# Graph network layer with normalised edge messages and gated node updates

A Trainium2 kernel in raw Bass, and a series of changes to it. Each change is traced through the code, then its result is given.

The kernel first runs 98 node groups of 512 rows, then 49 edge groups; the last node steps (98 to 103) ride inside the scalar engine's edge steps 0 to 5. The vector engine takes row statistics into `mv`, the scalar engine turns them into reciprocal standard deviations `rs` by `Ln` and `Exp`, and the tensor engine transposes rows and multiplies them into `py`. `post` on the scalar engine sums the squares of the product rows, and four-deep slots carry these values to the step that scales the rows. In the edge phase the vector engine keeps running sums of weighted messages in `acc`, which the tensor engine transposes through the one-bank PSUM tensor `pa`. Each stage has its own semaphore, counted per group, and consumers wait for the counts of the groups they need.

## The inputs

The reference program's inputs, by name, type and shape:

~~~text
x: float32 [50000, 128]
src: int32 [25000]
dst: int32 [25000]
edge_weight: float32 [25000]
L0_gnn_msg_w: float32 [256, 128]
L0_gnn_msg_b: float32 [128]
L0_gnn_msg_g: float32 [128]
L0_gnn_msg_beta: float32 [128]
L0_gnn_upd_w: float32 [256, 128]
L0_gnn_upd_b: float32 [128]
L0_gnn_upd_g: float32 [128]
L0_gnn_upd_beta: float32 [128]
L0_gnn_gate_w: float32 [128, 1]
L0_gnn_gate_b: float32 [1]
~~~

## The kernel

This version passes the check below. Parts that the changes do not touch are left out, as marked.

~~~python
from contextlib import ExitStack
import concourse.bass as bass
from concourse import mybir
N, E, H = 50000, 25000, 128
P = 128
G = 4
NG = -(-N // (P * G))
LAST_BASE = N - P * G
J = 196
EG = J // G
EPAD = P * J
FULL = E // J
REST = E - FULL * J
WIDE = 96
RING = 32
EARLY = 5
AHEAD = 7
REFILLED = 36
STAGED = 14
DIRECT = EG - STAGED
EPS = 1e-5
FAR = float(1 << 20)
TINY = 1e-30
NO_NODE = 1 << 17
EUN = 8
XS = 8
BORDERS1, VIOLATIONS, FLAG, BORDERS2, TARGETS, WEIGHTS, MATRICES, MESSAGE_W, INDICES = 3, 7, 8, 10, 11, 18, 21, 27, 37
f32, bf16, i32 = mybir.dt.float32, mybir.dt.bfloat16, mybir.dt.int32
u32, u8 = mybir.dt.uint32, mybir.dt.uint8
ALU, ACT, AX = mybir.AluOpType, mybir.ActivationFunctionType, mybir.AxisListType
class Group:
    def __init__(self, at, turn=None, un=0, bases=None):
        self.at, self.turn, self.un, self.bases = at, turn, un, bases
    def back(self, k):
        return Group(self.at - k, self.turn, self.un, self.bases)
    def times(self, c, d=0):
        return c * self.at + d if self.turn is None else self.turn * (c * self.un) + (c * self.at + d)
    def rounds(self, c, d=0, ring=4):
        a = c * (self.at // ring) + d
        return a if self.turn is None else self.turn * (c * self.un // ring) + a
class Steps:
    def __init__(self, sem, per):
        self.sem, self.per, self.eng, self.g, self.n = sem, per, None, None, 0
    def begin(self, eng, g):
        self.eng, self.g, self.n = eng, g, 0
    def mark(self, ins):
        self.n += 1
        assert self.n <= self.per
        ins.then_inc(self.sem, 1)
    def wait(self):
        self.eng.wait_ge(self.sem, self.g.times(self.per, self.n))
    def after(self, eng, g, n=None):
        eng.wait_ge(self.sem, g.times(self.per, self.per if n is None else n))
def run_steps(eng, step, n_groups, skew, lead, un, first=0, beside=None, until=None):
    turns = ((n_groups - 1 if until is None else until) - lead) // un
    stop = lead + turns * un
    for s in range(first, lead):
# ... lines 58 to 66 left out
def straight_steps(step, n_groups, skew, first, beside=None):
    for s in range(first, n_groups + skew):
        step(Group(s))
        if beside is not None and s >= n_groups:
            beside(Group(s - n_groups))
def live(g, n_groups):
    return g.turn is not None or 0 <= g.at < n_groups
def beyond(g, n):
    return g.turn is not None or g.at >= n
def build(nc, x, src, dst, edge_weight, msg_w, msg_b, msg_g, msg_beta, upd_w, upd_b, upd_g, upd_beta,
# ... lines 77 to 79 left out
    with ctx:
        def sb(name, shape, dt=f32):
            return ctx.enter_context(nc.sbuf_tensor(name, shape, dt))
        def sem(name):
            return ctx.enter_context(nc.semaphore(name))
        def sem4(name):
            return [sem(f"{name}{i}") for i in range(4)]
        sums_dram = nc.dram_tensor("running_sums", (EPAD, H), f32).ap()
        sorted_dram = nc.dram_tensor("sorted_edges", (EPAD, 4), i32).ap()
        staged_dram = nc.dram_tensor("staged_target_rows", (STAGED * P, G * H), f32).ap()
        ring = sb("ring", [P, RING * 2 * G * H])
        work = sb("work", [P, 14 * G * H])
        o = work[:, 0:4 * G * H].rearrange("p (a k h) -> p a k h", a=4, h=H)
        t_buf = work[:, 4 * G * H:8 * G * H].rearrange("p (a k h) -> p a k h", a=4, h=H)
        ht_dst = work[:, 8 * G * H:12 * G * H].rearrange("p (a f) -> p a f", a=4)
        ht_src = work[:, 12 * G * H:14 * G * H].rearrange("p (a f) -> p a f", a=2)
        bounce = [ht_src[:, i, :] for i in range(2)]
        hrow = sb("hrow", [P, 4, G, H])
        acc = sb("acc", [P, 4, G, H])
        at_ = sb("at", [P, 2, G * H])
        xload = sb("xload", [P, XS, G, H])
        junk = sb("junk", [P, 2, G, H], bf16)
        w_all = sb("w_all", [P, 4, H])
        w_u1 = sb("w_u1", [P, H + 1])
        g_msg = sb("g_msg", [P, H])
        be_msg = sb("be_msg", [P, H])
        g_upd = sb("g_upd", [P, H])
        be_upd = sb("be_upd", [P, H])
        ident = sb("ident", [P, P])
        ones = hrow[:, 0, 0, :]
        below, above = (junk[:, 0, :, :].rearrange("p k h -> p (k h)").bitcast(f32)[:, i * H:(i + 1) * H] for i in range(2))
        bias = hrow[0:1, 1:3, :, :].rearrange("p a b h -> p (a b h)")[:, 0:3 * (2 * H + 1)].rearrange(
            "p (c h) -> p c h", c=3)
        bias_sum = sb("bias_sum", [1, 2])
        bias_b = hrow[0:1, 3, :, :].rearrange("p b h -> p (b h)").bitcast(bf16)[:, 0:3 * (2 * H + 1)].rearrange(
            "p (c h) -> p c h", c=3)
        bias3 = sb("bias3", [3, 2 * H + 1], bf16)
        ones3 = sb("ones3", [3, P], bf16)
        wmean = sb("wmean", [P, 4])
        size_col = sb("size_col", [P, 1])
        st = sb("st", [P, 4, 2 * G, 6])
        mv = sb("mv", [P, 4, 16, 2])
        lnv = sb("lnv", [P, 4, 16])
        rs = sb("rs", [P, 4, 16])
        s_dif = sb("s_dif", [P, 2 * G])
        s_var = sb("s_var", [P, 2 * G])
        tail_mv = sb("tail_mv", [P, 2, 2])
        tail_st = sb("tail_st", [P, 6])
        tail_ln = sb("tail_ln", [P, 2])
        tail_rs = sb("tail_rs", [P, 2])
        tail_nb = sb("tail_nb", [P, 1])
        nb = sb("nb", [P, 4, 2 * G])
        ge = sb("ge", [P, 2, G])
        e1 = sb("e1", [P, 4, G])
        gt = sb("gt", [P, 4, G])
        omg = sb("omg", [P, 4, G])
        src_i = sb("src_i", [P, J], i32)
        cont_wb = sb("cont_wb", [P, 2 * J])
        dst_i = cont_wb[:, 0:J].bitcast(i32)
        w_f = cont_wb[:, J:2 * J]
        gidx = sb("gidx", [P, J], i32)
        sidx = sb("sidx", [P, J], i32)
        carry_m = sb("carry_m", [P, P])
        tidx = sb("tidx", [P, 3], i32)
        flag_i = sb("flag_i", [1, 1], i32)
        eps_col = sb("eps_col", [P, 1])
        prep = acc[:, :, :, :].rearrange("p a b c -> p (a b c)")
        def pre(i, n=J):
            return prep[:, i * (J + 4):i * (J + 4) + n]
        ones_j, run_f, run_b, is_last, cnt, viol, dst_f, is_first, ok = (pre(i) for i in range(9))
        cont = pre(9, J + 1)
# ... lines 151 to 158 left out
        TAIL_SLOT = EG - RING
# ... lines 160 to 168 left out
        pt = ctx.enter_context(nc.psum_tensor("pt", [P, 2, G * H], f32))
        pm = ctx.enter_context(nc.psum_tensor("pm", [P, G, H], f32))
        pa = ctx.enter_context(nc.psum_tensor("pa", [P, G * H], f32))
        py = ctx.enter_context(nc.psum_tensor("py", [P, 2, G, 2 * H], f32))
# ... lines 173 to 198 left out
        def stages(kind, names):
            return {n: Steps(sem(f"{kind}_{n}"), per) for n, per in names.items()}
        common = {
# ... lines 202 to 205 left out
            "gamma": 1, "beta": 1,
            "ln": 1, "rstd": 1,
            "h": 1,
            "ht": 1,
# ... lines 210 to 214 left out
        }
        nd = stages("node", common)
        tl = stages("tail", common)
        tl.update(stages("tail", {"msg": 1, "sum": 1, "aflip": 1, "at": 1}))
# ... lines 219 to 226 left out
                             "msg": 1,
                             "aflip": 1})
        def rows4(v):
            return v.rearrange("p (k h) -> p k h", h=H)
        def slot(g, part, n=G):
            a = (g.at % RING) * 2 * G * H + part * G * H
            return rows4(ring[:, a:a + n * H])
        def one_mark(L, eng, g, ins):
            L.begin(eng, g)
            L.mark(ins)
        def row_stats(L, g, rows, at):
            for m in range(rows.shape[1]):
                last = nc.vector.bn_stats(st[:, g.at % 4, at + m, :], rows[:, m, :])
            return last
        def aggregate(L, g, n):
            for m in range(n):
                last = nc.vector.bn_aggr(mv[:, (g.at + 1) % 4, m, :], st[:, g.at % 4, m, :])
            L.mark(last)
        def moment(L, g, n, which):
            s4 = (g.at + 1) % 4
            v = st[:, g.at % 4, 0:n, :]
            if which == 0:
                nc.vector.tensor_tensor(mv[:, s4, 0:n, 0], v[:, :, 1], v[:, :, 4], ALU.add)
                nc.vector.tensor_tensor(s_dif[:, 0:n], v[:, :, 1], v[:, :, 4], ALU.subtract)
                L.mark(nc.vector.tensor_tensor(s_var[:, 0:n], v[:, :, 2], v[:, :, 5], ALU.add))
            elif which == 1:
                L.mark(nc.vector.tensor_tensor(s_dif[:, 0:n], s_dif[:, 0:n], s_dif[:, 0:n], ALU.mult))
            else:
                L.mark(nc.vector.scalar_tensor_tensor(mv[:, s4, 0:n, 1], s_dif[:, 0:n], H / 4, s_var[:, 0:n],
                                                      ALU.mult, ALU.add))
        def logs(act, d, s, k, scale=1.0):
            one_mark(d["ln"], act, s, nc.scalar.activation(lnv[:, s.at % 4, 0:k], mv[:, s.at % 4, 0:k, 1], ACT.Ln,
                                                           bias=eps_col[:, :], scale=scale))
        def rstds(act, d, s, k):
            act.wait_ge(d["ln"].sem, s.times(1, 1))
            one_mark(d["rstd"], act, s, nc.scalar.activation(rs[:, s.at % 4, 0:k], lnv[:, s.at % 4, 0:k], ACT.Exp,
                                                             scale=-0.5))
        def minus_mean(dve, d, g, n, factor=-1.0):
            d["rstd"].after(dve, g.back(-1))
            s4 = (g.at + 1) % 4
            one_mark(d["nb"], dve, g, nc.vector.scalar_tensor_tensor(
                nb[:, s4, 0:n], mv[:, s4, 0:n, 0], factor, rs[:, s4, 0:n], ALU.mult, ALU.mult))
        def h_rows(g, dest, rows, at):
            s4 = (g.at + 1) % 4
            for m in range(rows.shape[1]):
                last = nc.scalar.activation(dest[:, m, :], rows[:, m, :], ACT.Relu, bias=nb[:, s4, at + m:at + m + 1],
                                            scale=rs[:, s4, at + m:at + m + 1])
            return last
        def squares(prod, slot, at, n=G, j=0, scale=float(H) ** -0.5):
            for k in range(n):
                last = nc.scalar.activation(junk[:, j, k, :], prod[:, k, 0:H], ACT.Square, scale=scale,
                                            accum_out=mv[:, slot, at + k, 1:2])
            return last
        def post(act, d, g, slot, at, n=G, scale=float(H) ** -0.5):
            d["upd"].after(act, g)
            squares(py[:, g.at % 2], slot, at, n, 0, scale)
            one_mark(d["post"], act, g, nc.scalar.activation(ge[:, g.at % 2, 0:n], py[:, g.at % 2, 0:n, H], ACT.Exp,
                                                             scale=-1.0))
        def gates(act, g, which):
            L, b = ed["gate"], g.at % 4
            if which == 0:
                ed["post"].after(act, g)
                L.begin(act, g)
                L.mark(nc.scalar.activation(e1[:, b, :], ge[:, g.at % 2, :], ACT.Ln, bias=1.0))
            else:
                L.wait()
                L.mark(nc.scalar.activation(gt[:, b, :], e1[:, b, :], ACT.Exp, scale=-1.0))
        def gated_relu(act, d, g, n=G, first=0, done=True):
            if first == 0:
                d["beta"].after(act, g)
            for k in range(first, n):
                last = nc.scalar.activation(t_buf[:, g.at % 4, k, :], t_buf[:, g.at % 4, k, :], ACT.Relu,
                                            scale=gt[:, g.at % 4, k:k + 1])
            if done:
                one_mark(d["relu"], act, g, last)
        def gain(dve, d, g, which, n=G):
            L, b = d["gain"], g.at % 4
            if which == 0:
                d["post"].after(dve, g)
                L.begin(dve, g)
                L.mark(nc.vector.tensor_scalar(e1[:, b, 0:n], ge[:, g.at % 2, 0:n], 1.0, None, ALU.add))
            elif which == 1:
                L.wait()
                L.mark(nc.vector.reciprocal(gt[:, b, 0:n], e1[:, b, 0:n]))
            else:
                L.wait()
                L.mark(nc.vector.tensor_scalar(omg[:, b, 0:n], gt[:, b, 0:n], -1.0, 1.0, ALU.mult, ALU.add))
        def mix_row(g, k, h, xr, dest):
            return nc.vector.scalar_tensor_tensor(dest[:, k, :], h[:, k, :], omg[:, g.at % 4, k:k + 1], xr[:, k, :],
                                                  ALU.mult, ALU.add)
        def over_rows(v, n=G):
            return v[:, :].unsqueeze(1).to_broadcast([P, n, H])
        def by_std(t, prod, slot, at, row, op=ALU.mult, n=G, before_last=None):
            for k in range(n):
                if k == n - 1 and before_last is not None:
                    before_last()
                last = nc.vector.scalar_tensor_tensor(t[:, k, :], prod[:, k, 0:H], rs[:, slot, at + k:at + k + 1],
                                                      row[:, :], ALU.mult, op)
            return last
        def beta(dve, d, g, t, by, n=G):
            d["gamma"].after(dve, g)
            one_mark(d["beta"], dve, g, nc.vector.tensor_tensor(t, t, over_rows(by, n), ALU.add))
        def final(eng, vec, d, g, dest, n=G):
            d["mix"].after(eng, g)
            d["relu"].after(eng, g)
            one_mark(d["final"], eng, g, vec.tensor_tensor(dest, dest, t_buf[:, g.at % 4, 0:n, :], ALU.add))
        block = ctx.enter_context(nc.Block(no_gpsimd_drain=True))
        @block.sync
        def _(sp):
            def edge_column(dest, a, landed, padded):
                sp.dma_start(dest[0:WIDE, :], a[0:WIDE * J].rearrange("(p j) -> p j", j=J)).then_inc(landed, 16)
                sp.wait_ge(s_memset, padded)
                sp.dma_start(dest[WIDE:FULL, :], a[WIDE * J:FULL * J].rearrange("(p j) -> p j", j=J)).then_inc(landed, 16)
                sp.dma_start(dest[FULL:FULL + 1, 0:REST], a[FULL * J:E].rearrange("(p j) -> p j", p=1)
                             ).then_inc(landed, 16)
            edge_column(dst_i, dst, s_dst, 1)
            def base(g):
                return LAST_BASE if g.turn is None and g.at == NG - 1 else g.times(P * G)
            def rows(t, g):
                b = base(g)
                v = t[b:b + P * G, :] if g.turn is None else t[bass.ds(b, P * G), :]
                return v.rearrange("(p k) h -> p k h", k=G)
            def node_step(s):
# ... lines 350 to 374 left out
            def edge_step(g):
                ed["sum"].after(sp, g)
                c = g.times(G)
                v = sums_v[:, c:c + G, :] if g.turn is None else sums_v[:, bass.ds(c, G), :]
                sp.dma_start(v, acc[:, g.at % 4]).then_inc(s_sums[g.at % 4], 16)
                i = g.at - 3 - (DIRECT - RING)
                if g.turn is None and 0 <= i < STAGED:
# ... lines 382 to 385 left out
                    if i >= 4:
                        sp.wait_ge(s_reload[i % 4], 16 * (i // 4))
                    sp.dma_start(slot(Group(q), 1), staged_dram[i * P:(i + 1) * P, :].rearrange("p (k h) -> p k h", k=G)
                                 ).then_inc(s_reload[i % 4], 16)
            run_steps(sp, edge_step, EG, 0, DIRECT - RING + 3 + STAGED, 4)
# ... lines 391 to 396 left out
        def _(pool):
            nc.gpsimd.memset(ones[:, :], 1.0)
            nc.gpsimd.memset(eps_col[:, :], EPS)
            nc.gpsimd.memset(ones3[:, :], 1.0)
            nc.gpsimd.iota(tidx[:, 2:3], [[0, 1]], base=0, channel_multiplier=J).then_inc(s_const, 1)
# ... lines 402 to 429 left out
            def gather(dest, rows, idx, s):
                pool.indirect_dma_start(out=dest, out_offset=None, in_=rows,
                                        in_offset=bass.IndirectOffsetOnAxis(ap=idx, axis=0),
                                        **(if_tail if rows is x else {})).then_inc(s, 16)
            def scatter(rows, idx, s):
                pool.indirect_dma_start(out=out, out_offset=bass.IndirectOffsetOnAxis(ap=idx, axis=0),
                                        in_=rows, in_offset=None, **if_tail).then_inc(s, 16)
            def gather_src(g, k):
                if k == 0 and g >= 4:
                    pool.wait_ge(s_gsrc[g % 4], G * 16 * (g // 4))
                c = g * G + k
                gather(slot(Group(g), 0)[:, k, :], x, src_i[:, c:c + 1], s_gsrc[g % 4])
            def gather_dst(g, k):
                if k == 0 and g >= 4:
                    pool.wait_ge(s_gdst[g % 4], G * 16 * (g // 4))
                c = g * G + k
                gather(slot(Group(g), 1)[:, k, :], x, gidx[:, c:c + 1], s_gdst[g % 4])
# ... lines 447 to 505 left out
        def _(dve):
            prep_n = [0]
            def link(ins):
                prep_n[0] += 1
                ins.then_inc(s_prep, 1)
                dve.wait_ge(s_prep, prep_n[0])
# ... lines 512 to 519 left out
            def node_rows(s):
# ... lines 521 to 524 left out
                if new:
                    dve.wait_ge(s_x[s.at % XS], s.rounds(16, 16, XS))
                    L = nd["stats"]
# ... lines 528 to 539 left out
                if fin:
# ... lines 541 to 543 left out
                    one_mark(nd["gamma"], dve, g, by_std(t_buf[:, g.at % 4], py[:, g.at % 2], s.at % 4, G, g_upd, ALU.mult, G,
                                                         L.wait if new else None))
                elif new:
                    L.wait()
# ... lines 548 to 555 left out
            def node_sum(s):
                f = s.back(6)
                if live(f, NG):
                    final(dve, nc.vector, nd, f, o[:, f.at % 4])
            def node_step(s):
                node_rows(s)
                node_sum(s)
            def border_columns():
                link(nc.vector.tensor_copy(dst_f, dst_i[:, :]))
                nc.vector.tensor_scalar(dbf, ones[:, :], dst_f[:, 0:1], None, ALU.mult)
                link(nc.vector.tensor_scalar(dbl, ones[:, :], dst_f[:, J - 1:J], None, ALU.mult))
# ... lines 567 to 581 left out
            with dve.If(unordered > 0):
                fall = [0]
                def flink(ins, n=None):
                    fall[0] += 1
                    ins.then_inc(s_fall, 1)
                    dve.wait_ge(s_fall, fall[0] if n is None else n)
                nc.vector.memset(keys[:, E:EPAD], float(NO_NODE))
                nc.vector.memset(rec[:, :], 0)
# ... lines 590 to 593 left out
                with dve.Fori(0, J) as t:
# ... lines 595 to 598 left out
                    nc.vector.scalar_tensor_tensor(scr, key_cols[:, :, bass.ds(t, 1)].rearrange("p q a -> p (q a)"), d,
                                                   above[:, :], ALU.is_equal, ALU.mult,
                                                   accum_out=col[:, 6:7]).then_inc(s_fall, 1)
                    dve.wait_ge(s_fall, t * 3 + 2)
                    nc.vector.tensor_scalar(key_cols[:, :, bass.ds(t, 1)], key_cols[:, :, bass.ds(t, 1)], 0.5, None,
# ... lines 604 to 645 left out
            link(nc.vector.tensor_tensor(bias[0:1, 2, :], bias[0:1, 1, :], bias_b[0:1, 1, :], ALU.subtract))
            nc.vector.tensor_copy(bias_b[0:1, 2, :], bias[0:1, 2, :]).then_inc(s_bsplit, 1)
            dve.wait_ge(s_bsplit, 1)
            assert prep_n[0] == WEIGHTS, prep_n
# ... lines 650 to 677 left out
            def edge_step(s, node=None):
# ... lines 679 to 685 left out
                def mix_early(upto):
                    for k in range(early, upto):
                        mix_row(g, k, h_dst[:, (g.at + NG) % XS], slot(g, 1), o[:, g.at % 4])
                    return upto
                drained = fin and s.at >= EG
# ... lines 691 to 700 left out
                if new:
                    dve.wait_ge(s_gsrc[s.at % 4], s.rounds(G * 16, G * 16))
                    L = ed["stats"]
                    row_stats(L, s, slot(s, 0), 0)
                if live(s.back(1), EG):
                    minus_mean(dve, ed, s.back(1), 2 * G, -0.5)
                q = s.back(3)
                if live(q, EG):
# ... lines 709 to 711 left out
                    one_mark(ed["gamma_m"], dve, q, by_std(acc[:, q.at % 4], pm, s.at % 4, 2 * G, be_msg, ALU.add))
                if node is not None:
                    node_rows(node)
                if fin:
                    ed["rstd"].after(dve, s)
                    one_mark(ed["gamma"], dve, g, by_std(t_buf[:, g.at % 4], py[:, g.at % 2], s.at % 4, 3 * G, g_upd))
                    beta(dve, ed, g, t_buf[:, g.at % 4], be_upd)
                if new:
                    L.begin(dve, s)
                    if s.at >= DIRECT:
                        dve.wait_ge(s_reload[(s.at - DIRECT) % 4], 16 * ((s.at - DIRECT) // 4) + 16)
                    else:
                        dve.wait_ge(s_gdst[s.at % 4], s.rounds(G * 16, G * 16))
                    L.mark(row_stats(L, s, slot(s, 1), G))
                if live(q, EG):
                    weights = cont_wb[:, q.at * 2 * G + G:(q.at + 1) * 2 * G]
                    ed["gamma_m"].after(dve, q)
                    one_mark(ed["msgw"], dve, q, nc.vector.scalar_tensor_tensor(
                        acc[:, q.at % 4], acc[:, q.at % 4], 0.0, weights.unsqueeze(2).to_broadcast([P, G, H]),
                        ALU.max, ALU.mult))
                if node is not None:
                    node_sum(node)
                if fin and not drained:
                    ed["rest"].after(dve, g)
                    if beyond(g, 4):
                        dve.wait_ge(s_scat[g.at % 4], g.rounds(16 * G))
                    else:
                        dve.wait_ge(s_st[g.at], 16 * len(range(g.at, NG, 4)))
                if summing:
                    ed["msgw"].after(dve, m)
                    before = acc[:, (m.at - 1) % 4, G - 1, :]
                    S = ed["sum"]
                    S.begin(dve, m)
                for k in range(G):
# ... lines 746 to 751 left out
                    if fin and k >= early:
                        last = mix_row(g, k, h_dst[:, (g.at + NG) % XS], slot(g, 1), o[:, g.at % 4])
                    if new and k in (0, 2):
                        L.wait()
# ... lines 756 to 761 left out
                if s.turn is None and s.at == 0:
# ... lines 763 to 765 left out
                    link(nc.vector.scalar_tensor_tensor(cnt, is_last, col[:, 13:14], cnt, ALU.mult, ALU.add))
                    nc.vector.tensor_scalar(col[:, 16:17], col[:, 10:11], float(J), None, ALU.is_equal)
                    link(nc.vector.tensor_scalar(cnt, cnt, -1.0, None, ALU.add))
                elif s.turn is None and s.at == 1:
# ... lines 770 to 781 left out
                elif s.turn is None and s.at == 3:
# ... lines 783 to 785 left out
                    nc.vector.tensor_scalar(col[:, 20:21], col[:, 19:20], -FAR, FAR, ALU.mult, ALU.add)
                    link(nc.vector.scalar_tensor_tensor(ok, dst_f, float(N), ok, ALU.is_lt, ALU.mult))
                elif s.turn is None and s.at == 4:
                    link(nc.vector.tensor_scalar(ok, ok, -FAR, FAR, ALU.mult, ALU.add))
# ... lines 790 to 799 left out
            def tail_step(s):
                L = tl["stats"]
# ... lines 802 to 820 left out
            ed["final"].after(dve, Group(EG - 1))
            dve.wait_ge(tl["rstd"].sem, 2)
            one_mark(tl["gamma"], dve, z, nc.vector.scalar_tensor_tensor(
                t_buf[:, 0, 0, :], py[:, 0, 0, 0:H], tail_rs[:, 1:2], g_upd[:, :], ALU.mult, ALU.mult))
            beta(dve, tl, z, t_buf[:, 0, 0:1], be_upd, 1)
            final(dve, nc.vector, tl, z, tail_o.unsqueeze(1), 1)
        @block.scalar
        def _(act):
            act.dma_start(w_all[:, 0:2, :], msg_w.rearrange("(a p) h -> p a h", p=P)).then_inc(s_w, 16)
            act.dma_start(w_all[:, 2:4, :], upd_w.rearrange("(a p) h -> p a h", p=P)).then_inc(s_w, 16)
            act.dma_start(bias[0:1, 0, 0:H], msg_b.rearrange("(a h) -> a h", a=1)).then_inc(s_w, 16)
            act.dma_start(bias[0:1, 0, H:2 * H], upd_b.rearrange("(a h) -> a h", a=1)).then_inc(s_w, 16)
            act.dma_start(bias[0:1, 0, 2 * H:2 * H + 1], gate_b.rearrange("(a h) -> a h", a=1)).then_inc(s_w, 16)
            act.dma_start(w_u1[:, H:H + 1], gate_w).then_inc(s_w, 16)
            for dest, a in ((g_msg, msg_g), (be_msg, msg_beta), (g_upd, upd_g), (be_upd, upd_beta)):
                act.dma_start(dest[:, :], a.partition_broadcast(P)).then_inc(s_w, 16)
            act.dma_start(size_col[:, :], msg_g.rearrange("(h a) -> h a", a=1)).then_inc(s_w, 16)
            nc.scalar.preload_act_table_set("natural_log_exp_and_others")
            act.wait_ge(s_prep, BORDERS1)
            def evacuate(d, g, dest, source, func, stage, flip):
                d[flip].after(act, g)
                one_mark(d[stage], act, g, nc.scalar.activation(dest, source, func))
            def node_step(s):
                r = s.back(6)
                if live(r, NG):
                    gated_relu(act, nd, r, 1, done=False)
                if live(s.back(1), NG):
                    nd["stats"].after(act, s.back(1))
                if live(s.back(4), NG):
                    nd["post"].after(act, s.back(4))
                logs(act, nd, s, 2 * G)
                filling = not beyond(s, 4)
                if filling:
                    rstds(act, nd, s, 2 * G)
                g = s.back(2)
                if live(g, NG):
                    evacuate(nd, g, ht_dst[:, g.at % 4, :], pt[:, g.at % 2, :], ACT.Copy, "ht", "flip")
                if not filling:
                    rstds(act, nd, s, 2 * G)
                if live(r, NG):
                    gated_relu(act, nd, r, first=1)
                node_h(s)
                node_post(s)
            def node_h(s):
                g = s.back(1)
                if live(g, NG):
                    nd["nb"].after(act, g)
                    one_mark(nd["h"], act, g, h_rows(g, hrow[:, g.at % 4], xload[:, g.at % XS], 0))
            def node_post(s):
                if live(s.back(3), NG):
                    post(act, nd, s.back(3), (s.at + 1) % 4, G)
            def edge_step(s, node=None):
                if live(s.back(1), EG):
                    ed["stats"].after(act, s.back(1))
                if live(s.back(7), EG):
                    ed["post"].after(act, s.back(7))
                if live(s.back(3), EG):
                    ed["square_m"].after(act, s.back(3))
                logs(act, ed, s, 4 * G, 1.0 / H)
                rstds(act, ed, s, 4 * G)
                if node is not None and live(node.back(4), NG):
                    if live(node.back(1), NG):
                        nd["stats"].after(act, node.back(1))
                    nd["post"].after(act, node.back(4))
                    logs(act, nd, node, 2 * G)
                    rstds(act, nd, node, 2 * G)
                g = s.back(2)
                if live(g, EG):
                    ed["flip"].after(act, g, 1)
                    if g.turn is None and g.at == 0:
                        for b in range(2):
                            act.wait_ge(s_staged[b], 16 * STAGED // 2)
                    nc.scalar.activation(ht_src[:, g.at % 2, :], pt[:, 0, :], ACT.Copy)
                    ed["flip"].after(act, g)
                    one_mark(ed["ht"], act, g, nc.scalar.activation(ht_dst[:, (g.at + NG) % 4, :], pt[:, 1, :], ACT.Copy))
                if node is not None:
                    n = node.back(2)
                    if live(n, NG):
                        evacuate(nd, n, ht_dst[:, n.at % 4, :], pt[:, n.at % 2, :], ACT.Copy, "ht", "flip")
                    if live(node.back(6), NG):
                        gated_relu(act, nd, node.back(6))
                g = s.back(5)
                if live(g, EG):
                    evacuate(ed, g, at_[:, g.at % 2, :], pa[:, :], ACT.Copy, "at", "aflip")
                if live(s.back(6), EG):
                    post(act, ed, s.back(6), (s.at + 1) % 4, 3 * G, G, 1.0)
                g = s.back(1)
                if live(g, EG):
                    ed["nb"].after(act, g)
                    H_ = ed["h"]
                    H_.begin(act, g)
                    H_.mark(h_rows(g, hrow[:, (g.at + NG) % 4], slot(g, 0), 0))
                if node is not None:
                    node_h(node)
                if live(s.back(6), EG):
                    gates(act, s.back(6), 0)
                if live(g, EG):
                    H_.mark(h_rows(g, h_dst[:, (g.at + NG) % XS], slot(g, 1), G))
                if node is not None:
                    node_post(node)
                if live(s.back(6), EG):
                    gates(act, s.back(6), 1)
# ... lines 923 to 925 left out
                if live(s.back(2), EG):
                    ed["msg"].after(act, s.back(2))
                    one_mark(ed["square_m"], act, s.back(2), squares(pm, (s.at + 1) % 4, 2 * G, G, 1, 1.0))
            run_steps(act, node_step, NG, 0, 9, 8)
            for s in range(6):
                edge_step(Group(s), Group(NG + s))
            z = Group(0)
            def tail_std(n):
                nc.scalar.activation(tail_ln[:, n:n + 1], tail_mv[:, n, 1:2], ACT.Ln, bias=eps_col[:, :]
                                     ).then_inc(tl["ln"].sem, 1)
                act.wait_ge(tl["ln"].sem, n + 1)
                nc.scalar.activation(tail_rs[:, n:n + 1], tail_ln[:, n:n + 1], ACT.Exp, scale=-0.5
                                     ).then_inc(tl["rstd"].sem, 1)
            def tail_step(s):
                if s.at == 3:
                    tl["stats"].after(act, z)
                    tail_std(0)
                elif s.at == 5:
                    tl["nb"].after(act, z)
                    one_mark(tl["h"], act, z, nc.scalar.activation(tail_h, tail_x, ACT.Relu, bias=tail_nb[:, :],
                                                                   scale=tail_rs[:, 0:1]))
            straight_steps(edge_step, EG, 7, 6, tail_step)
            evacuate(tl, z, ht_dst[:, 0, 0:H], pt[:, 0, 0:H], ACT.Copy, "ht", "flip")
            evacuate(tl, z, at_[:, 1, 0:H], pa[:, 0:H], ACT.Copy, "at", "aflip")
            tl["upd"].after(act, z)
            nc.scalar.activation(junk[:, 0, 0, :], py[:, 0, 0, 0:H], ACT.Square, scale=float(H) ** -0.5,
                                 accum_out=tail_mv[:, 1, 1:2])
            one_mark(tl["post"], act, z, nc.scalar.activation(ge[:, 0, 0:1], py[:, 0, 0:1, H], ACT.Exp, scale=-1.0))
            tl["post"].after(act, z)
            tail_std(1)
            gated_relu(act, tl, z, 1)
        @block.tensor
        def _(pe):
            def flip(dest, rows):
                for k in range(rows.shape[1]):
                    last = nc.tensor.transpose(dest[:, k * H:(k + 1) * H], rows[:, k, :], ident[:, :])
                return last
            def put_bias(dest, lo, hi):
                n = dest.shape[1]
                nc.tensor.matmul(dest, ones3[:, :], bias3[:, lo:hi].unsqueeze(1).to_broadcast([3, n, hi - lo]),
                                 start=True, stop=False)
            def spread(dest, column_spread):
                return nc.tensor.matmul(dest, column_spread, ident[:, :], start=True, stop=True)
# ... lines 969 to 976 left out
            def node_step(s):
# ... lines 978 to 982 left out
                if live(g, NG):
# ... lines 984 to 986 left out
                    for k in range(0, G, 2):
                        put_bias(py[:, g.at % 2, k:k + 2, 0:H + 1], H, 2 * H + 1)
                    for k in range(G):
                        last = nc.tensor.matmul(py[:, g.at % 2, k, 0:H + 1], ht_dst[:, g.at % 4, k * H:(k + 1) * H],
                                                w_u1[:, :], start=False, stop=k % 2 == 1)
                    one_mark(nd["upd"], pe, g, last)
            def edge_step(s):
                g = s.back(5)
                if live(g, EG):
                    ed["sum"].after(pe, g)
                    one_mark(ed["aflip"], pe, g, flip(pa[:, :], acc[:, g.at % 4]))
                g = s.back(2)
                if live(g, EG):
# ... lines 1000 to 1016 left out
                if live(g, EG):
                    if beyond(g, 2):
                        ed["gamma"].after(pe, g.back(2))
                    else:
                        nd["gamma"].after(pe, Group(NG - 1))
                    ed["at"].after(pe, g)
                    for k in range(0, G, 2):
                        put_bias(py[:, g.at % 2, k:k + 2, 0:H + 1], H, 2 * H + 1)
                    for k in range(G):
                        nc.tensor.matmul(py[:, g.at % 2, k, 0:H], at_[:, g.at % 2, k * H:(k + 1) * H], w_all[:, 3, :],
                                         start=False, stop=False)
                        last = nc.tensor.matmul(py[:, g.at % 2, k, 0:H + 1], ht_dst[:, (g.at + NG) % 4, k * H:(k + 1) * H],
                                                w_u1[:, :], start=False, stop=k % 2 == 1)
                    one_mark(ed["upd"], pe, g, last)
# ... lines 1031 to 1050 left out
            pe.wait_ge(tl["sum"].sem, 1)
            nc.tensor.transpose(pa[:, 0:H], tail_a, ident[:, :]).then_inc(tl["aflip"].sem, 1)
            tl["ht"].after(pe, z)
            tl["at"].after(pe, z)
# ... lines 1055 to 1058 left out
INPUTS = ["x", "src", "dst", "edge_weight"] + ["L0_gnn_" + n for n in (
    "msg_w", "msg_b", "msg_g", "msg_beta", "upd_w", "upd_b", "upd_g", "upd_beta", "gate_w", "gate_b")]
def kernel(**inputs):
# ... lines 1062 to 1066 left out
    for name in INPUTS:
        a = np.ascontiguousarray(inputs[name])
        arrays[f"in_{name}"] = a
        args.append(nc.dram_tensor(f"in_{name}", a.shape, mybir.dt.from_np(a.dtype), kind="ExternalInput").ap())
    out = nc.dram_tensor("out", (N, H), f32, kind="ExternalOutput").ap()
# ... lines 1072 to 1075 left out
~~~

## The check

Each version is built for the chip and then run in the instruction-level simulator with its race detector on. The run must end, and the outputs must be finite and agree with the reference within bounds. A version can fail by a data race (a PSUM bank conflict among them), a semaphore race, a deadlock, NaN or inf, wrong values, a read of memory that it has not written, or a refusal by the build. The simulator fills memory that was never written with NaN and refuses most reads of bytes that still belong to an earlier tile.

## Change 1, to the kernel above

~~~diff
--- before.py
+++ after.py
@@ -277,9 +277,16 @@
                 last = nc.scalar.activation(junk[:, j, k, :], prod[:, k, 0:H], ACT.Square, scale=scale,
                                             accum_out=mv[:, slot, at + k, 1:2])
             return last
+        def node_squares(prod, slot):
+            for k in range(G):
+                nc.scalar.activation(junk[:, 0, k, :], prod[:, k, 0:H], ACT.Square, scale=float(H) ** -0.5,
+                                     accum_out=pa[:, slot * G + k:slot * G + k + 1])
         def post(act, d, g, slot, at, n=G, scale=float(H) ** -0.5):
             d["upd"].after(act, g)
-            squares(py[:, g.at % 2], slot, at, n, 0, scale)
+            if d is nd:
+                node_squares(py[:, g.at % 2], slot)
+            else:
+                squares(py[:, g.at % 2], slot, at, n, 0, scale)
             one_mark(d["post"], act, g, nc.scalar.activation(ge[:, g.at % 2, 0:n], py[:, g.at % 2, 0:n, H], ACT.Exp,
                                                              scale=-1.0))
         def gates(act, g, which):
~~~

The change adds `node_squares`, and for the node stages `post` now accumulates the sums of squares into columns of `pa` instead of `mv`. Two things are to be checked: whether the columns `G:2 * G` of `mv` that `logs` reads for node steps hold the sums of the product rows, and whether `pa` has no other user while node groups are in flight.

For `d is nd`, `node_squares` now sends the four sums to `pa[:, slot * G + k]`. `logs(act, nd, s, 2 * G)` still reads `mv[:, s.at % 4, 0:8, 1]`, and `by_std(t_buf[:, g.at % 4], py[:, g.at % 2], s.at % 4, G, ...)` scales the product rows by `rs` from columns 4 to 7. The kernel reads those `mv` cells in all four slots at steps 0 to 3, ahead of the first `post`, so they are not unwritten. They just carry no sum of any `py` row.

The last group shows it best. Its logarithm is taken in edge step 3, as node step 101, from slot 1. Edge step 1 read the same cells as edge group 0's second moments, with scale `1.0 / H` because they are sums over 128 columns; the node call uses scale 1.0.

As for `pa`, its flips wait on `ed["sum"]`, an edge-phase count, and `nd["post"]` is still marked once per group, so every wait is met. Every node group is scaled by a deviation that is not its own, and the outputs are wrong.

Verdict: it gives wrong values.

Result: the version gave wrong values.

~~~text
output 0 (50000, 128): relative error 1.253e-01 (under 2e-2 is asked for); farthest at (49820, 89): 0.24354174733161926 for 3.8210184574127197
~~~

## Change 2, to the kernel above

~~~diff
--- before.py
+++ after.py
@@ -254,6 +254,11 @@
             else:
                 L.mark(nc.vector.scalar_tensor_tensor(mv[:, s4, 0:n, 1], s_dif[:, 0:n], H / 4, s_var[:, 0:n],
                                                       ALU.mult, ALU.add))
+        def logs_node(act, s):
+            c = s.at % 4
+            nc.scalar.activation(lnv[:, c, 0:G], mv[:, c, 0:G, 1], ACT.Ln, bias=eps_col[:, :])
+            squares_of = pa[:, c * G:c * G + G] if live(s.back(4), NG) else mv[:, c, G:2 * G, 1]
+            one_mark(nd["ln"], act, s, nc.scalar.activation(lnv[:, c, G:2 * G], squares_of, ACT.Ln, bias=eps_col[:, :]))
         def logs(act, d, s, k, scale=1.0):
             one_mark(d["ln"], act, s, nc.scalar.activation(lnv[:, s.at % 4, 0:k], mv[:, s.at % 4, 0:k, 1], ACT.Ln,
                                                            bias=eps_col[:, :], scale=scale))
@@ -277,9 +282,16 @@
                 last = nc.scalar.activation(junk[:, j, k, :], prod[:, k, 0:H], ACT.Square, scale=scale,
                                             accum_out=mv[:, slot, at + k, 1:2])
             return last
+        def node_squares(prod, slot):
+            for k in range(G):
+                nc.scalar.activation(junk[:, 0, k, :], prod[:, k, 0:H], ACT.Square, scale=float(H) ** -0.5,
+                                     accum_out=pa[:, slot * G + k:slot * G + k + 1])
         def post(act, d, g, slot, at, n=G, scale=float(H) ** -0.5):
             d["upd"].after(act, g)
-            squares(py[:, g.at % 2], slot, at, n, 0, scale)
+            if d is nd:
+                node_squares(py[:, g.at % 2], slot)
+            else:
+                squares(py[:, g.at % 2], slot, at, n, 0, scale)
             one_mark(d["post"], act, g, nc.scalar.activation(ge[:, g.at % 2, 0:n], py[:, g.at % 2, 0:n, H], ACT.Exp,
                                                              scale=-1.0))
         def gates(act, g, which):
@@ -848,7 +860,7 @@
                     nd["stats"].after(act, s.back(1))
                 if live(s.back(4), NG):
                     nd["post"].after(act, s.back(4))
-                logs(act, nd, s, 2 * G)
+                logs_node(act, s)
                 filling = not beyond(s, 4)
                 if filling:
                     rstds(act, nd, s, 2 * G)
@@ -882,7 +894,7 @@
                     if live(node.back(1), NG):
                         nd["stats"].after(act, node.back(1))
                     nd["post"].after(act, node.back(4))
-                    logs(act, nd, node, 2 * G)
+                    logs_node(act, node)
                     rstds(act, nd, node, 2 * G)
                 g = s.back(2)
                 if live(g, EG):
~~~

The change moves the node stages' sums of squares from `mv` to `pa`: `post` writes them through `node_squares`, and `logs_node` reads them in both `node_step` and `edge_step`. Two things are to be checked: whether each `logs_node` reads the columns of `pa` that `post` filled for the same group, and whether the last node read of `pa` precedes the tensor engine's first `aflip` write there.

At step t, `post` handles group t - 3 and passes slot `(s.at + 1) % 4`. At step s, `logs_node` takes `c = s.at % 4`, which is the slot filled at step s - 1 for group s - 4, and `nd["post"].after(act, s.back(4))` stands before it. Slots cover columns 0 to 15 of a 512-column fp32 bank; the Trainium skill's PSUM page allows 4-byte scalar writes there. Steps 0 to 3 have no live group s - 4 and read `mv`. In `edge_step`, nodes 98 to 101 read columns 8, 12, 0 and 4 onward, for groups 94 to 97.

The last read is node 101's, in edge step 3. `rstds` then waits until `nd["ln"]` is 102, so that read has ended before `gated_relu` marks `nd["relu"]` for group 95. On the vector side edge group 0 gets `msgw` in edge step 3, and `node_sum(node)`, whose `final` waits for that same relu, stands before `if summing:`. The first flip waits on `ed["sum"]`, so it writes `pa` after every node read.

Verdict: it passes the check.

Result: the version passed the check.

## Change 3, on top of change 2

~~~diff
--- before.py
+++ after.py
@@ -894,7 +894,7 @@
                     if live(node.back(1), NG):
                         nd["stats"].after(act, node.back(1))
                     nd["post"].after(act, node.back(4))
-                    logs_node(act, node)
+                    logs(act, nd, node, 2 * G)
                     rstds(act, nd, node, 2 * G)
                 g = s.back(2)
                 if live(g, EG):
~~~

The change returns the node half of the scalar engine's `edge_step` to `logs`, which reads `2 * G` values from `mv`, while `node_step` keeps `logs_node` and `post` keeps `node_squares`. Two things are to be checked: whether `logs_node` in `node_step` reads the columns of `pa` filled for its group, and whether `mv[:, node.at % 4, G:2 * G, 1]` holds the current sums of squares in `edge_step`.

In `node_step`, `logs_node` at step s reads `pa` columns from `(s.at % 4) * G`, and `post` at step s - 1 wrote group s - 4 with slot `(s.at + 1) % 4`, the same number. `nd["post"].after(act, s.back(4))` precedes the read. Groups 0 to 93, handled at steps 4 to 97, are scaled correctly.

In `edge_step`, nodes 98 to 101 take the logarithms for groups 94 to 97. Their sums go to `pa` through `node_squares`, but `logs(act, nd, node, 2 * G)` reads `mv[:, node.at % 4, 4:8, 1]`. For node 101 that is slot 1. Edge group 0 has its second moments in the same slot, `(0 + 1) % 4`, over columns 0 to 7, and edge step 1 reads them there with scale `1.0 / H`, since they are sums over 128 columns. Edge step 3 then takes them for the node rows with scale 1.0, a variance in units 128 times too large.

The counts on `nd["ln"]` and `nd["rstd"]` are unchanged, so nothing stalls. `by_std` divides the last groups, rows 48,128 to 49,999, by deviations that are not theirs.

Verdict: it gives wrong values.

Result: the version gave wrong values.

~~~text
output 0 (50000, 128): relative error 3.426e-02 (under 2e-2 is asked for); farthest at (49820, 89): 0.24354174733161926 for 3.8210184574127197
~~~
